# A change to a kernel

A Trainium2 kernel in raw Bass. Each change is traced through the code before it is run; then its result is given, and at the end why.

## The inputs

From the reference program:

~~~python
kernel_name = 'mk_seq_postln_d1_jaxref_r2_3c4de4'
_drawn_inputs = setup_inputs
def setup_inputs(seed: int=0):
    np.random.seed(seed)
    _w = jnp.asarray
    def _L0_attn_setup():
        import jax, jax.numpy as jnp
        import numpy as np
        B, S, D_IN, D_H = (8, 1024, 512, 512)
        LR = 0.01
        key = jax.random.key(seed)
        ks = jax.random.split(key, 6)
        return {'in_seq': jax.random.normal(ks[0], (B, S, D_IN), jnp.float32), 'theta_K': jax.random.normal(ks[1], (D_H, D_IN), jnp.float32) * 0.02, 'theta_V': jax.random.normal(ks[2], (D_H, D_IN), jnp.float32) * 0.02, 'theta_Q': jax.random.normal(ks[3], (D_H, D_IN), jnp.float32) * 0.02, 'W0': jax.random.normal(ks[4], (D_H, D_H), jnp.float32) * 0.02, 'b0': jnp.zeros((D_H,), jnp.float32)}
    _L0_attn_in = _L0_attn_setup()
    def _L0_ffn_setup():
        import jax, jax.numpy as jnp
        import numpy as np
        E = 8
        K = 2
        key = jax.random.key(seed)
        ks = jax.random.split(key, 8)
        B, T, d = (4, 1024, 512)
        h = 4 * d // E
        s = 0.02
        X = jax.random.normal(ks[0], (B, T, d), jnp.float32)
        routing_W = jax.random.normal(ks[1], (E, d), jnp.float32) * s
        expert_bias = jnp.zeros((E,), jnp.float32)
        sW1 = jax.random.normal(ks[2], (d, h), jnp.float32) * s
        sb1 = jnp.zeros((h,), jnp.float32)
        sW2 = jax.random.normal(ks[3], (h, d), jnp.float32) * s
        sb2 = jnp.zeros((d,), jnp.float32)
        rW1 = jax.random.normal(ks[4], (E, d, h), jnp.float32) * s
        rb1 = jnp.zeros((E, h), jnp.float32)
        rW2 = jax.random.normal(ks[5], (E, h, d), jnp.float32) * s
        rb2 = jnp.zeros((E, d), jnp.float32)
        return dict(X=X, routing_W=routing_W, expert_bias=expert_bias, sW1=sW1, sb1=sb1, sW2=sW2, sb2=sb2, rW1=rW1, rb1=rb1, rW2=rW2, rb2=rb2)
    _L0_ffn_in = _L0_ffn_setup()
    _d = {'L0_attn_in_seq': _L0_attn_in['in_seq'], 'L0_attn_theta_K': _L0_attn_in['theta_K'], 'L0_attn_theta_V': _L0_attn_in['theta_V'], 'L0_attn_theta_Q': _L0_attn_in['theta_Q'], 'L0_attn_W0': _L0_attn_in['W0'], 'L0_attn_b0': _L0_attn_in['b0'], 'L0_ffn_routing_W': _L0_ffn_in['routing_W'], 'L0_ffn_expert_bias': _L0_ffn_in['expert_bias'], 'L0_ffn_sW1': _L0_ffn_in['sW1'], 'L0_ffn_sb1': _L0_ffn_in['sb1'], 'L0_ffn_sW2': _L0_ffn_in['sW2'], 'L0_ffn_sb2': _L0_ffn_in['sb2'], 'L0_ffn_rW1': _L0_ffn_in['rW1'], 'L0_ffn_rb1': _L0_ffn_in['rb1'], 'L0_ffn_rW2': _L0_ffn_in['rW2'], 'L0_ffn_rb2': _L0_ffn_in['rb2']}
    _x0 = _d['L0_attn_in_seq']
    _d['L0_attn_in_seq'] = jax.random.normal(jax.random.fold_in(jax.random.key(seed), 1), (2, 4096, 512), dtype=_x0.dtype)
    del _x0
    return _d
def setup_inputs(seed=0):
    import zlib
    import numpy as np
    out = dict(_drawn_inputs(seed))
    spreads = {'L0_attn_b0': (0.0, 0.1),
     'L0_ffn_expert_bias': (0.0, 0.1),
     'L0_ffn_sb1': (0.0, 0.506),
     'L0_ffn_sb2': (0.0, 0.1),
     'L0_ffn_rb1': (0.0, 0.324),
     'L0_ffn_rb2': (0.0, 0.1)}
    factors = {'L0_attn_theta_K': 3.154, 'L0_attn_theta_V': 3.217}
    for name, (base, spread) in spreads.items():
        noise = np.random.default_rng([zlib.crc32(name.encode()), seed]).standard_normal(out[name].shape)
        drawn = base * np.exp(spread * noise) if base else spread * noise
        out[name] = jnp.asarray(drawn.astype(out[name].dtype))
    for name, factor in factors.items():
        out[name] = (out[name] * factor).astype(out[name].dtype)
    return out
~~~

## The kernel

This version passes the check below. Parts that the changes do not touch are left out, as marked.

~~~python
from contextlib import ExitStack
import numpy as np
import concourse.bass as bass
from concourse import mybir
F32 = mybir.dt.float32
F32R = mybir.dt.float32r
BF16 = mybir.dt.bfloat16
I32 = mybir.dt.int32
AX = mybir.AxisListType
ALU = mybir.AluOpType
ACT = mybir.ActivationFunctionType
P = 128
D = 512
KC = D // P
NB = 2
E = 8
H = 256
WC = 2 * KC * H + 2 * 2 * D
LRC = 0.01 * 2.0 / D
EPS = 1e-5
LEVELS = [2, 4, 8, 16, 32, 64]
class Count:
    def __init__(self, sem):
        self.sem, self.n, self.queue, self.waited = sem, 0, [], {}
    def wait(self, *tokens):
        for token in tokens:
            if token is None:
                continue
            sem, value = token
            if self.waited.get(id(sem), 0) < value:
                self.waited[id(sem)] = value
                self.queue.append(lambda e, sem=sem, value=value: e.wait_ge(sem, value))
    def run(self, f, done=True):
        if not done:
            self.queue.append(f)
            return None
        self.n += 1
        self.queue.append(lambda e: f(e).then_inc(self.sem, 1))
        return self.sem, self.n
    def replay(self, e):
        for f in self.queue:
            f(e)
class Loads:
    def __init__(self, sems):
        self.sems, self.counts, self.at = sems, [0] * len(sems), 0
    def start(self, queue, dst, src):
        i = self.at % len(self.sems)
        self.at += 1
        self.counts[i] += 16
        sem = self.sems[i]
        queue.wait((sem, self.counts[i] - 16) if self.counts[i] > 16 else None)
        queue.queue.append(lambda e: e.dma_start(dst, src).then_inc(sem, 16))
        return sem, self.counts[i]
    def all(self):
        return [(s, c) for s, c in zip(self.sems, self.counts) if c]
def groups_of(NT):
    sizes = GROUPS if sum(GROUPS) == NT else [NT - NT // 2, NT // 2]
    out, step, slot = [], 0, 0
    for n in sizes:
        tiles, slots = NB * n, 2 * NB * n + E
        out.append(dict(step=step, steps=n, tile=NB * step, tiles=tiles, slot=slot, slots=slots))
        step, slot = step + n, slot + slots
    return out, slot
def program(nc, a, out):
    NT = a["xT"].shape[0]
    groups, n_slots = groups_of(NT)
    NTL = NB * NT
    x1d = nc.dram_tensor("x1d", (NTL * P, D), F32, kind="Internal").ap()
    x1td = nc.dram_tensor("x1td", (NTL, P, KC, P), F32, kind="Internal").ap()
    zd = nc.dram_tensor("zd", (NTL, P, D), F32, kind="Internal").ap()
    xs = {g["step"]: nc.dram_tensor(f"xs{g['step']}", (g["slots"] * P, D), F32, kind="Internal").ap() for g in groups}
    ys = {g["step"]: nc.dram_tensor(f"ys{g['step']}", (g["slots"] * P, D), F32, kind="Internal").ap() for g in groups}
    bd = nc.dram_tensor("bd", (3, (E + 1) * (H + D)), BF16, kind="Internal").ap()
    ctx = ExitStack()
    with ctx:
        def sem(name):
            return ctx.enter_context(nc.semaphore(name))
        def sb(name, shape, dt=F32):
            return ctx.enter_context(nc.sbuf_tensor(name, [P] + shape, dt))
        def loads(name, n):
            return Loads([sem(f"{name}{i}") for i in range(n)])
        k = Kernel()
        k.nc, k.a, k.out, k.NT, k.NTL, k.groups, k.n_slots = nc, a, out, NT, NTL, groups, n_slots
        k.x1d, k.x1td, k.zd, k.xs, k.ys, k.bd = x1d, x1td, zd, xs, ys, bd
        k.pe, k.act, k.dve, k.pool, k.sp = (Count(sem(f"s_{n}")) for n in ("pe", "act", "dve", "pool", "sp"))
        k.d_const, k.d_x, k.d_xt = loads("d_const", 4), loads("d_x", 2), loads("d_xt", 2)
        k.d_x1, k.d_x1t = loads("d_x1", 4), loads("d_x1t", 4)
        k.d_zero, k.d_pad, k.d_again, k.d_scatter = loads("d_zero", 4), loads("d_pad", 2), loads("d_again", 2), loads("d_scatter", 4)
        k.d_w, k.d_sh, k.d_z, k.d_slot, k.d_y = loads("d_w", 4), loads("d_sh", 4), loads("d_z", 4), loads("d_slot", 4), loads("d_y", 4)
        k.d_zin, k.d_gather, k.d_out = loads("d_zin", 4), loads("d_gather", 4), loads("d_out", 4)
        k.banks = ctx.enter_context(nc.psum_tensor("banks", [P, 8, D], F32))
        k.done = {}
        k.ident = sb("ident", [P])
        k.smallc = sb("smallc", [128])
        k.LG = sb("LG", [max(g["tiles"] for g in groups), E])
        k.onesb, k.trib = sb("onesb", [P], BF16), sb("trib", [P], BF16)
        k.POS = sb("POS", [2, NTL, 1], I32)
        k.WT = sb("WT", [2, NTL])
        k.EX = sb("EX", [n_slots], I32)
        k.PAD = sb("PAD", [E, 1], I32)
        k.mhalf = sb("mhalf", [2])
        k.RG = sb("RG", [5 * D - D // 2])
        phase1(k)
        phase2(k)
        for d in (k.d_out, k.d_x1, k.d_x1t, k.d_z, k.d_y, k.d_zero):
            k.sp.wait(*d.all())
        block = ctx.enter_context(nc.Block())
        @block.tensor
        def _(e):
            k.pe.replay(e)
        @block.scalar
        def _(e):
            k.act.replay(e)
        @block.vector
        def _(e):
            k.dve.replay(e)
        @block.gpsimd
        def _(e):
            k.pool.replay(e)
        @block.sync
        def _(e):
            k.sp.replay(e)
class Kernel:
    def __init__(self):
        self.tasks, self.readers = 0, {}
    def need(self, *keys):
        return [self.done.get(x) for x in keys]
    def bank(self):
        i = self.tasks
        self.tasks += 1
        self.freed = self.readers.pop(i - 8, [])
        self.pe.wait(*self.freed)
        self.readers[i] = []
        return i, self.banks[:, i % 8, :]
    def mm(self, o, lhsT, rhs, start, stop, done=False):
        return self.pe.run(lambda e: e.matmul(o, lhsT, rhs, start=start, stop=stop, skip_group_check=True), done)
    def mm3(self, o, lhsT, rhs, start, stop, done=False):
        (lh, ll), (rh, rl) = lhsT, rhs
        self.mm(o, ll, rh, start, False)
        self.mm(o, lh, rl, False, False)
        return self.mm(o, lh, rh, False, stop, done)
def f32(ap):
    return ap.bitcast(F32)
def copy(eng, o, i, scale=1.0):
    return eng.run(lambda e: e.activation(o, i, ACT.Copy, scale=scale))
def tt(eng, o, a, b, op):
    return eng.run(lambda e: e.tensor_tensor(o, a, b, op))
def stt(eng, o, i, s, b, op0, op1):
    return eng.run(lambda e: e.scalar_tensor_tensor(out=o, in0=i, scalar=s, in1=b, op0=op0, op1=op1))
def phase1(k):
    a, NT, done, need, bank, readers, mm, mm3 = k.a, k.NT, k.done, k.need, k.bank, k.readers, k.mm, k.mm3
    pe, act, dve, pool, sp, nc = k.pe, k.act, k.dve, k.pool, k.sp, k.nc
    ctx = ExitStack()
    with ctx:
        def sb(name, shape, dt=F32):
            return ctx.enter_context(nc.sbuf_tensor(name, [P] + shape, dt))
        def pair(name, shape):
            return sb(name + "_hi", shape, F32R), sb(name + "_lo", shape, F32R)
        thK, thV, thQ = (pair(n, [KC, D]) for n in ("thK", "thV", "thQ"))
        S = [sb(f"S{b}", [KC, D]) for b in range(NB)]
        Sp = [pair(f"S{b}p", [KC, D]) for b in range(NB)]
        B = sb("B", [NB, D])
        X = sb("X", [NB, D])
        XT = sb("XT", [KC, NB, P])
        XTp = pair("XTp", [KC, NB, P])
        Kf = sb("Kf", [D])
        Kp = [pair(f"Kp{i}", [NB, D]) for i in range(2)]
        KQ = pair("KQ", [KC, NB, 3, P])
        V = sb("V", [NB, D])
        Pp = pair("Pp", [NB, D])
        Up = pair("Up", [NB, D])
        LT = sb("LT", [NB, P])
        MM = sb("MM", [2, NB, P])
        T1 = sb("T1", [NB, P])
        ATp = [pair(f"ATp{i}", [NB, P]) for i in range(2)]
        MTp = pair("MTp", [NB, P])
        st = sb("st", [NB, 6])
        mv = sb("mv", [NB, 2])
        sd = sb("sd", [NB, 2])
        XTo = sb("XTo", [KC, P])
        rw = sb("rw", [KC, E])
        onesr = sb("onesr", [P], F32R)
        ident = k.ident[:]
# ... lines 184 to 186 left out
        m1 = cst[:, 2:4, :]
        levb = sb("levb", [len(LEVELS), P], BF16)
        mlev = {s: levb[:, i, :] for i, s in enumerate(LEVELS)}
        router = Router(k)
# ... lines 191 to 202 left out
        def split_theta(n, w):
            act.wait(t_land[n])
            hi = copy(act, w[0][:], land[n][:])
            dve.wait(t_land[n], hi)
            lo = tt(dve, w[1][:], land[n][:], f32(w[0][:]), ALU.subtract)
            t_w[n] = (hi, lo)
# ... lines 209 to 218 left out
        done["lev"] = dve.run(lambda e: e.tensor_copy(levb[:].rearrange("p c n -> p (c n)"), k.RG[:, 0:n_lev]))
# ... lines 220 to 233 left out
        tb = [k.d_const.start(sp, B[:, b, :], a["b0"].broadcast_to([P, D])) for b in range(NB)]
# ... lines 235 to 238 left out
        def load_x(t):
            sp.wait(*need(("x1d", 2 * t - 2), ("x1d", 2 * t - 1), ("x1t", t - 1, 0), ("x1t", t - 1, 1)))
            done["X", t] = k.d_x.start(sp, X[:], a["x"][t])
        def load_xt(t):
            sp.wait(*need(("XThi", t - 1), ("XTlo", t - 1)))
            done["XT", t] = k.d_xt.start(sp, XT[:], a["xT"][t])
        def split_xt(t):
            for e in (act, pool):
                e.wait(*need(("XT", t), ("K", t - 1, 1), ("Q", t - 1), ("V", t - 1, 0), ("V", t - 1, 1)))
            done["XThi", t] = copy(act, XTp[0][:], XT[:])
            pool.wait(done["XThi", t])
            done["XTlo", t] = tt(pool, XTp[1][:], XT[:], f32(XTp[0][:]), ALU.subtract)
        def xt(dc, b):
            return XTp[0][:, dc, b, :], XTp[1][:, dc, b, :]
        def both(p, *i):
            return tuple(x[(slice(None),) + i] for x in p)
        def k_proj(t, b):
            i, o = bank()
            pe.wait(*need(("XThi", t), ("XTlo", t)), *t_w["thK"])
            for dc in range(KC):
                tok = mm3(o, xt(dc, b), both(thK, dc, slice(None)), dc == 0, dc == KC - 1, dc == KC - 1)
            done["K", t, b] = tok
            hi, lo = Kp[t % 2]
            act.wait(tok, *need(("Kt", t - b, 1 - b), ("S", t - 2, b, KC - 1, "pe")))
            done["Kf", t, b] = copy(act, Kf[:], o)
            done["Khi", t, b] = copy(act, hi[:, b, :], o)
            dve.wait(done["Khi", t, b])
            done["Klo", t, b] = tt(dve, lo[:, b, :], o, f32(hi[:, b, :]), ALU.subtract)
            readers[i] = [done["Khi", t, b], done["Klo", t, b]]
        def v_proj(t, b):
            i, o = bank()
            pe.wait(*need(("XThi", t), ("XTlo", t)), *t_w["thV"])
            for dc in range(KC):
                tok = mm3(o, xt(dc, b), both(thV, dc, slice(None)), dc == 0, dc == KC - 1, dc == KC - 1)
            done["V", t, b] = tok
            act.wait(tok, *need(("Pf", t - 1, b)))
            done["Vf", t, b] = copy(act, V[:, b, :], o)
            readers[i] = [done["Vf", t, b]]
        def vb(t, b):
            pool.wait(*need(("Vf", t, b), ("B", t, b)))
            done["VB", t, b] = tt(pool, V[:, b, :], V[:, b, :], B[:, b, :], ALU.subtract)
        def k_turn(t, b):
            i, o = bank()
            pe.wait(done["Kf", t, b], done["ident"])
            for ec in range(KC):
                tok = pe.run(lambda e, ec=ec: e.transpose(o[:, ec * P:(ec + 1) * P], Kf[:, ec * P:(ec + 1) * P], ident), ec == KC - 1)
            done["Kt", t, b] = tok
            ov = o.rearrange("p (e n) -> p e n", e=KC)
            act.wait(tok, done["P", t - 1, b] if t else None, *need(("A", t - 1)))
            done["KThi", t, b] = copy(act, KQ[0][:, :, b, 1, :], ov, -1.0)
            dve.wait(done["KThi", t, b])
            done["KTlo", t, b] = stt(dve, KQ[1][:, :, b, 1, :], ov, -1.0, f32(KQ[0][:, :, b, 1, :]), ALU.mult, ALU.subtract)
            readers[i] = [done["KThi", t, b], done["KTlo", t, b]]
        def q_proj(t, h):
            i, o = bank()
            pe.wait(*need(("XThi", t), ("XTlo", t)), *t_w["thQ"])
            for j in range(2):
                ec = 2 * h + j
                for dc in range(KC):
                    tok = mm3(o[:, j * 256:(j + 1) * 256], both(thQ, dc, slice(ec * P, (ec + 1) * P)),
                              both(XTp, dc), dc == 0, dc == KC - 1, dc == KC - 1)
            done["Q", t] = tok
            ov = o.rearrange("p (e b n) -> p e b n", e=2, b=NB)
            dst = [x[:, 2 * h:2 * h + 2, :, 2 * (t % 2), :] for x in KQ]
            act.wait(tok, *need(("O", t - 2, 0), ("O", t - 2, 1), ("A", t - 2)))
            hi = copy(act, dst[0], ov)
            dve.wait(hi)
            lo = tt(dve, dst[1], ov, f32(dst[0]), ALU.subtract)
            done["Qhi", t, h], done["Qlo", t, h] = hi, lo
            readers[i] = [hi, lo]
        def scores(t):
            i, o = bank()
            pe.wait(*need(*[(n, t, b) for n in ("KThi", "KTlo", "Qhi", "Qlo") for b in range(NB)]))
            for b in range(NB):
                for ec in range(KC):
                    tok = mm3(o[:, b * 256:(b + 1) * 256], both(KQ, ec, b, 1, slice(None)),
                              tuple(x[:, ec, b, t % 2:t % 2 + 2, :].rearrange("p k n -> p (k n)") for x in KQ),
                              ec == 0, ec == KC - 1, ec == KC - 1)
            done["A", t] = tok
            ov = o.rearrange("p (b k n) -> p b k n", b=NB, k=2)
            g, kq = ov[:, :, 1 - t % 2, :], ov[:, :, t % 2, :]
            dve.wait(tok, t_cst, done["ident"], *need(("N", t - 1, 64), ("T", t - 1, 64), ("MTlo", t - 1), ("MThi", t - 1)))
            bc = [P, NB, P]
            done["LT", t] = stt(dve, LT[:], g, 1.0, mLT.unsqueeze(1).to_broadcast(bc), ALU.add, ALU.mult)
            for j in range(2):
                m = stt(dve, MM[:, j, :, :], g, 1.0, m1[:, j, :].unsqueeze(1).to_broadcast(bc), ALU.add, ALU.mult)
            af = stt(dve, kq, kq, -1.0, mAT.unsqueeze(1).to_broadcast(bc), ALU.add, ALU.mult)
            dve.wait(m)
            mmv = MM[:].rearrange("p k b n -> p (k b) n")
            done["M", t, 2] = tt(dve, mmv, mmv, ident.unsqueeze(1).to_broadcast([P, 2 * NB, P]), ALU.add)
            hi, lo = ATp[t % 2]
            act.wait(af, *need(("O", t - 2, 0), ("O", t - 2, 1)))
            done["AThi", t] = copy(act, hi[:], kq)
            dve.wait(af, done["AThi", t])
            done["ATlo", t] = tt(dve, lo[:], kq, f32(hi[:]), ALU.subtract)
            readers[i] = [done["AThi", t], done["ATlo", t]]
        def inv_t(t, s):
            i, o = bank()
            pe.wait(*need(("M", t, s), ("LT", t)))
            for b in range(NB):
                tok = mm(o[:, b * P:(b + 1) * P], LT[:, b, :], MM[:, 0, b, :], True, True, b == 1)
            done["T", t, s] = tok
            dve.wait(tok, done["lev"], *need(("N", t, s // 2)))
            ov = o[:, 0:256].rearrange("p (b n) -> p b n", b=NB)
            done["T1", t, s] = tt(dve, T1[:], ov, mlev[s].unsqueeze(1).to_broadcast([P, NB, P]), ALU.mult)
            readers[i] = [done["T1", t, s]]
        def inv_n(t, s):
            i, o = bank()
            pe.wait(done["T1", t, s])
            last = s == 64
            for b in range(NB):
                if not last:
                    mm(o[:, b * P:(b + 1) * P], MM[:, 1, b, :], T1[:, b, :], True, True)
                tok = mm(o[:, (2 + b) * P:(3 + b) * P], T1[:, b, :], MM[:, 1, b, :], True, True, b == 1)
            done["N", t, s] = tok
            dve.wait(tok, done["M", t, s])
            if not last:
                mmv = MM[:].rearrange("p k b n -> p (k b n)")
                done["M", t, 2 * s] = tt(dve, mmv, mmv, o, ALU.subtract)
                readers[i] = [done["M", t, 2 * s]]
                return
            mt = MM[:, 1, :, :].rearrange("p b n -> p (b n)")
            m = tt(dve, mt, mt, o[:, 256:512], ALU.subtract)
            readers[i] = [m]
            hi, lo = (x[:].rearrange("p b n -> p (b n)") for x in MTp)
            act.wait(m, *need(("U", t - 1, 0), ("U", t - 1, 1)))
            done["MThi", t] = copy(act, hi, mt)
            dve.wait(m, done["MThi", t])
            done["MTlo", t] = tt(dve, lo, mt, f32(hi), ALU.subtract)
        def p_part(t, b):
            i, o = bank()
            pe.wait(*need(("KThi", t, b), ("KTlo", t, b)))
            for ec in range(KC):
                pe.wait(*need(("Shi", t, b, ec), ("S", t, b, ec)))
                tok = mm3(o, both(KQ, ec, b, 1, slice(None)), both(Sp[b], ec, slice(None)), ec == 0, ec == KC - 1, ec == KC - 1)
            done["P", t, b] = tok
            dve.wait(tok, done["VB", t, b])
            done["Pf", t, b] = tt(dve, o, o, V[:, b, :], ALU.add)
            act.wait(done["Pf", t, b], *need(("U", t - 1, b)))
            done["Phi", t, b] = copy(act, Pp[0][:, b, :], o)
            dve.wait(done["Pf", t, b], done["Phi", t, b])
            done["Plo", t, b] = tt(dve, Pp[1][:, b, :], o, f32(Pp[0][:, b, :]), ALU.subtract)
            readers[i] = [done["Phi", t, b], done["Plo", t, b]]
        def u_part(t, b):
            i, o = bank()
            pe.wait(*need(("Phi", t, b), ("Plo", t, b), ("MThi", t), ("MTlo", t)))
            tok = mm3(o, both(MTp, b, slice(None)), both(Pp, b, slice(None)), True, True, True)
            done["U", t, b] = tok
            act.wait(tok, *need(("dB", t - 1, b)))
            done["Uhi", t, b] = copy(act, Up[0][:, b, :], o, LRC)
            dve.wait(done["Uhi", t, b])
            done["Ulo", t, b] = stt(dve, Up[1][:, b, :], o, LRC, f32(Up[0][:, b, :]), ALU.mult, ALU.subtract)
            readers[i] = [done["Uhi", t, b], done["Ulo", t, b]]
        def o_part(t, b):
            i, o = bank()
            pe.wait(*need(("Qhi", t, 0), ("Qhi", t, 1), ("Qlo", t, 0), ("Qlo", t, 1)))
            for ec in range(KC):
                mm3(o, both(KQ, ec, b, 2 * (t % 2), slice(None)), both(Sp[b], ec, slice(None)), ec == 0, False)
            pe.wait(*need(("AThi", t), ("ATlo", t), ("Uhi", t, b), ("Ulo", t, b)))
            tok = mm3(o, both(ATp[t % 2], b, slice(None)), both(Up, b, slice(None)), False, True, True)
            done["O", t, b] = tok
            dve.wait(tok, done["XB", t])
            done["R", t, b] = tt(dve, X[:, b, :], o, X[:, b, :], ALU.add)
            readers[i] = [done["R", t, b]]
            dve.wait(done["R", t, b])
            z = dve.run(lambda e: e.bn_stats(st[:, b, :], X[:, b, :]))
            dve.wait(z)
            z = dve.run(lambda e: e.bn_aggr(mv[:, b, :], st[:, b, :]))
            pool.wait(z, done["half"])
            z = pool.run(lambda e: e.tensor_scalar(sd[:, b, 0:1], mv[:, b, 1:2], EPS, None, ALU.add))
            pool.wait(z)
            done["rs", t, b] = tt(pool, sd[:, b, 1:2], sd[:, b, 0:1], k.mhalf[:, 0:1], ALU.pow)
        def norm(t, b):
            dve.wait(done["rs", t, b])
            z = dve.run(lambda e: e.tensor_scalar(X[:, b, :], X[:, b, :], mv[:, b, 0:1], sd[:, b, 1:2], ALU.subtract, ALU.mult))
            done["x1", t, b] = z
            sp.wait(z)
            n = NB * t + b
            done["x1d", n] = k.d_x1.start(sp, k.x1d[n * P:(n + 1) * P, :], X[:, b, :])
        def turn_x1(t, b):
            n = NB * t + b
            i, o = bank()
            pe.wait(done["x1", t, b])
            for dc in range(KC):
                tok = pe.run(lambda e, dc=dc: e.transpose(o[:, dc * P:(dc + 1) * P], X[:, b, dc * P:(dc + 1) * P], ident), dc == KC - 1)
            done["x1t", t, b] = tok
            act.wait(tok, *need(("x1td", n - 1), ("lg", n - 1)))
            done["XTo", n] = copy(act, XTo[:].rearrange("p c n -> p (c n)"), o)
            readers[i] = [done["XTo", n]]
            sp.wait(done["XTo", n])
            done["x1td", n] = k.d_x1t.start(sp, k.x1td[n], XTo[:])
        def logits(t, b):
            n = NB * t + b
            g = next(g for g in k.groups if g["step"] <= t < g["step"] + g["steps"])
            i, o = bank()
            pe.wait(t_rw, done["XTo", n])
            for dc in range(KC):
                tok = mm(o[:, 0:E], XTo[:, dc, :], rw[:, dc, :], dc == 0, dc == KC - 1, dc == KC - 1)
            done["lg", n] = tok
            dve.wait(tok, *need(("Zs", t - 1)))
            done["LG", n] = dve.run(lambda e: e.tensor_copy(k.LG[:, n - g["tile"], :], o[:, 0:E]))
            readers[i] = [done["LG", n]]
        def xb(t):
            pool.wait(*need(("X", t), ("B", t, 0), ("B", t, 1)))
            done["XB", t] = tt(pool, X[:], X[:], B[:], ALU.add)
        def s_part(t, b, ec):
            i, o = bank()
            hi, lo = Kp[t % 2]
            w = slice(ec * P, (ec + 1) * P)
            pe.wait(*need(("Khi", t, b), ("Klo", t, b), ("Uhi", t, b), ("Ulo", t, b)))
            tok = mm3(o, (hi[:, b, w], lo[:, b, w]), both(Up, b, slice(None)), True, True, True)
            done["S", t, b, ec, "pe"] = tok
            dve.wait(tok, *need(("Shi", t, b, ec), ("S", t, b, ec)))
            m = tt(dve, S[b][:, ec, :], S[b][:, ec, :], o, ALU.add)
            readers[i] = [m]
            act.wait(m, done["O", t, b])
            done["Shi", t + 1, b, ec] = copy(act, Sp[b][0][:, ec, :], S[b][:, ec, :])
            pool.wait(m, done["Shi", t + 1, b, ec])
            done["S", t + 1, b, ec] = tt(pool, Sp[b][1][:, ec, :], S[b][:, ec, :], f32(Sp[b][0][:, ec, :]), ALU.subtract)
        def b_part(t, b):
            i, o = bank()
            pe.wait(done["ones"], *need(("Uhi", t, b), ("Ulo", t, b)))
            mm(o, onesr[:], Up[1][:, b, :], True, False)
            tok = mm(o, onesr[:], Up[0][:, b, :], False, True, True)
            done["dB", t, b] = tok
            dve.wait(tok, done["XB", t], done["VB", t, b], *need(("B", t, b)))
            done["B", t + 1, b] = tt(dve, B[:, b, :], B[:, b, :], o, ALU.add)
            readers[i] = [done["B", t + 1, b]]
        def inverse(t):
            r = []
            for s in LEVELS:
                r += [lambda s=s: inv_t(t, s), lambda s=s: inv_n(t, s)]
            return r
        k.later, k.route = [], []
        k.router = router
        def run(*parts):
            for f in parts:
                if f is not None:
                    f()
                    router.tick(4)
        def front(t, inv):
            if t >= NT:
                return
            run(lambda: k_proj(t, 0), lambda: k_turn(t, 0), lambda: k_proj(t, 1), lambda: k_turn(t, 1),
                lambda: q_proj(t, 0), lambda: q_proj(t, 1), lambda: scores(t), lambda: v_proj(t, 0), lambda: v_proj(t, 1))
        front(0, None)
        if NT > 1:
            load_xt(1)
            split_xt(1)
        if NT > 2:
            load_xt(2)
        inv = inverse(0)
        run(*inv[:9])
        inv = inv[9:]
        router.clear()
        for b in range(NB):
            vb(0, b)
        for t in range(NT):
            n = t + 1
            more = n < NT
            xb(t)
            run(lambda: p_part(t, 0), inv[0], lambda: p_part(t, 1), inv[1])
            if more:
                run(lambda: k_proj(n, 0))
            run(inv[2])
            if more:
                run(lambda: k_turn(n, 0), lambda: k_proj(n, 1))
            run(lambda: u_part(t, 0), lambda: u_part(t, 1))
            if more:
                run(lambda: k_turn(n, 1), lambda: q_proj(n, 0))
            run(lambda: o_part(t, 0))
            if more:
                run(lambda: q_proj(n, 1))
            run(lambda: norm(t, 0), lambda: o_part(t, 1))
            if more:
                run(lambda: scores(n), lambda: v_proj(n, 0))
                inv = inverse(n)
            else:
                inv = [None] * 12
            run(inv[0])
            if more:
                run(lambda: v_proj(n, 1))
            run(lambda: norm(t, 1), inv[1], lambda: s_part(t, 0, 0), lambda: b_part(t, 0), lambda: s_part(t, 0, 1), inv[2],
                lambda: s_part(t, 0, 2), lambda: s_part(t, 0, 3), inv[3],
                lambda: s_part(t, 1, 0), lambda: b_part(t, 1), lambda: s_part(t, 1, 1), inv[4],
                lambda: s_part(t, 1, 2), lambda: s_part(t, 1, 3), inv[5], lambda: turn_x1(t, 0), inv[6],
                lambda: logits(t, 0), inv[7], lambda: turn_x1(t, 1), inv[8], lambda: logits(t, 1))
            inv = inv[9:]
            if more:
                vb(n, 0)
                vb(n, 1)
                load_x(n)
            if t + 2 < NT:
                split_xt(t + 2)
            if t + 3 < NT:
                load_xt(t + 3)
# ... lines 535 to 548 left out
def bias_parts(k, a):
# ... lines 550 to 553 left out
    part = k.RG[0:r, 2 * w:2 * w + w // 2].bitcast(BF16)
    sp.wait(k.done["lev"], k.done["ones"], k.done["onesb"])
    t = k.d_const.start(sp, x, a["bias"])
    yield
    for i in range(3):
        src = x if i == 0 else rest
# ... lines 560 to 562 left out
        if i < 2:
            dve.wait(tt(dve, rest, src, part, ALU.subtract))
        sp.wait(z)
        t = k.d_const.start(sp, k.bd[i, :].rearrange("(x n) -> x n", n=w), part)
# ... lines 567 to 569 left out
class Router:
    def __init__(self, k):
        self.k = k
        T = max(g["tiles"] for g in k.groups)
        NS = max(g["slots"] for g in k.groups)
        at = [0]
        def take(n):
            at[0] += n
            return k.RG[:, at[0] - n:at[0]]
        def grid(a, b):
            return take(a * b).rearrange("p (a b) -> p a b", b=b)
        self.Z, self.U, self.V, self.A, self.O1, self.O2 = (grid(T, E) for _ in range(6))
        self.SEL = take(T * E // 2).bitcast(BF16).rearrange("p (a b) -> p a b", b=E)
        self.TOT, self.INC = grid(E, T), grid(E, T)
        self.M = take(T)
# ... lines 585 to 589 left out
        self.top = at[0]
        self.last = None
        self.steps = []
    def tick(self, n):
        for _ in range(n):
            if self.steps:
                if next(self.steps[0], "end") == "end":
                    self.steps.pop(0)
    def clear(self):
        k = self.k
        k.pool.wait(k.done["lev"], k.done["ones"], k.done["onesb"])
        z = k.pool.run(lambda e: e.memset(self.again, 0.0))
        k.done["zero"] = z
        k.sp.wait(z)
        for g in k.groups:
            for j in range(g["slots"] - E, g["slots"]):
                k.d_zero.start(k.sp, k.xs[g["step"]][j * P:(j + 1) * P, :], self.again)
    def route(self, g):
        k, c = self.k, self.c
        dve, act, pool, pe, need, done = k.dve, k.act, k.pool, k.pe, k.need, k.done
        T, n0, NS = g["tiles"], g["tile"], g["slots"]
        Z, U, V, A, O1, O2, SEL = (x[:, 0:T, :] for x in (self.Z, self.U, self.V, self.A, self.O1, self.O2, self.SEL))
        M = self.M[:, 0:T]
# ... lines 613 to 616 left out
        full = [P, T, E]
        chain = [self.last]
        def row(x):
            return x.unsqueeze(1).to_broadcast(full)
        def col(x):
            return x.unsqueeze(2).to_broadcast(full)
        def step(f):
            dve.wait(chain[0])
            chain[0] = dve.run(f)
            return chain[0]
        dve.wait(*need("small", ("LG", n0 + T - 1)))
        done["Zs", g["step"] + g["steps"] - 1] = step(lambda e: e.tensor_tensor(Z, k.LG[:, 0:T, :], row(bias), ALU.add))
        yield
# ... lines 630 to 647 left out
        yield
        step(lambda e: e.reciprocal(V, V))
        yield
        step(lambda e: e.tensor_tensor(A, A, V, ALU.mult))
        yield
        step(lambda e: e.tensor_tensor(A, A, U, ALU.mult))
        yield
        z = step(lambda e: e.scalar_tensor_tensor(out=A, in0=Z, scalar=0.0, in1=A, op0=ALU.max, op1=ALU.add))
        yield
        pool.wait(z, done["half"])
        z = pool.run(lambda e: e.tensor_tensor(A, A, k.mhalf[:, 1:2].unsqueeze(2).to_broadcast(full), ALU.pow))
        dve.wait(z)
        def best(i, oh):
            w = k.WT[:, i, n0:n0 + T]
            step(lambda e: e.tensor_reduce(w, A, AX.X, ALU.max))
            yield
            step(lambda e: e.tensor_tensor(U, A, col(w), ALU.is_equal))
            yield
            step(lambda e: e.tensor_tensor(U, U, row(rev), ALU.mult))
            yield
            step(lambda e: e.tensor_reduce(M, U, AX.X, ALU.max))
            yield
            step(lambda e: e.tensor_tensor(oh, row(rev), col(M), ALU.is_equal))
            yield
            if i == 0:
                step(lambda e: e.scalar_tensor_tensor(out=A, in0=oh, scalar=-3e38, in1=A, op0=ALU.mult, op1=ALU.add))
                yield
        yield from best(0, O1)
        yield from best(1, O2)
        z = step(lambda e: e.tensor_tensor(SEL, O1, O2, ALU.add))
        yield
        i, o = k.bank()
        pe.wait(z, done["onesb"])
        selv = SEL.rearrange("p t e -> p (t e)")
        k.mm(o[:, 0:T * E], k.trib[:], selv, True, True)
        tok = k.mm(o[:, 256:256 + T * E], k.onesb[:], selv, True, True, True)
        dve.wait(tok)
        TOT, INC = self.TOT[:, :, 0:T], self.INC[:, :, 0:T]
        step(lambda e: e.tensor_copy(V, o[:, 0:T * E].rearrange("p (t e) -> p t e", e=E)))
        yield
        z = step(lambda e: e.tensor_copy(TOT, o[:, 256:256 + T * E].rearrange("p (t e) -> p e t", e=E)))
        yield
        k.readers[i] = [z]
        dve.wait(z)
        ones_t = k.onesb[:, 0:T]
# ... lines 693 to 722 left out
        k.readers[j] = [step(lambda e: e.tensor_reduce(exf, cmp, AX.X, ALU.add))]
        yield
        done["EX", g["slot"]] = step(lambda e: e.tensor_scalar(k.EX[:, g["slot"]:g["slot"] + NS], exf, float(E - 1), None, ALU.min))
        yield
        step(lambda e: e.tensor_tensor(INC, INC, TOT, ALU.subtract))
        yield
        step(lambda e: e.tensor_tensor(INC, INC, c["off"][:].unsqueeze(2).to_broadcast([P, E, T]), ALU.add))
        yield
        z = step(lambda e: e.tensor_tensor(V, V, INC.rearrange("p e t -> p t e"), ALU.add))
        yield
        def slot_of(i, oh):
            step(lambda e: e.tensor_tensor(U, oh, V, ALU.mult))
            yield
            step(lambda e: e.tensor_reduce(M, U, AX.X, ALU.add))
            yield
            step(lambda e: e.tensor_copy(k.POS[:, i, n0:n0 + T, 0], M))
            yield
        yield from slot_of(0, O1)
        yield from slot_of(1, O2)
        z = chain[0]
        done["POS", g["step"]] = z
        pool.wait(done["pad"], *k.d_zero.all(), *k.d_scatter.all())
        pool.wait(*k.d_again.all())
        z = pool.run(lambda e: e.memset(self.again, 0.0))
        pool.wait(z)
        tok = []
        for x in range(E):
            tok.append(self.indirect(k.d_pad, k.xs[g["step"]], k.PAD[:, x, :], self.again, bound=NS * P - 1))
            yield
        done["padded", g["step"]] = tok[-2:]
        self.last = chain[0]
        k.later += [(g, n) for n in range(g["tile"], g["tile"] + g["tiles"])]
    def indirect(self, stream, dst, idx, src, bound=None, gather=False):
        i = stream.at % len(stream.sems)
        stream.at += 1
        sem = stream.sems[i]
        if stream.counts[i]:
            self.k.pool.wait((sem, stream.counts[i]))
        stream.counts[i] += 16
        off = bass.IndirectOffsetOnAxis(ap=idx, axis=0)
        more = {} if bound is None else dict(bounds_check=bound, oob_is_err=False)
        if gather:
            self.k.pool.queue.append(lambda e: e.indirect_dma_start(dst, None, src, off, **more).then_inc(sem, 16))
        else:
            self.k.pool.queue.append(lambda e: e.indirect_dma_start(dst, off, src, None, **more).then_inc(sem, 16))
        return sem, stream.counts[i]
    def scatter(self, g, n):
        k = self.k
        k.sp.wait(k.done["x1d", n], *k.done.get(("scattered", n - 1), []), *k.done["padded", g["step"]])
        t = k.d_again.start(k.sp, self.again, k.x1d[n * P:(n + 1) * P, :])
        k.pool.wait(t, k.done["POS", g["step"]], *k.done["padded", g["step"]])
        k.done["scattered", n] = [self.indirect(k.d_scatter, k.xs[g["step"]], k.POS[:, j, n, :], self.again) for j in range(2)]
def phase2(k):
    a, done, need, bank, readers, mm, mm3 = k.a, k.done, k.need, k.bank, k.readers, k.mm, k.mm3
# ... lines 777 to 779 left out
    with ctx:
        def sb(name, shape, dt=F32):
            return ctx.enter_context(nc.sbuf_tensor("b_" + name, [P] + shape, dt))
        W = sb("W", [(E + 1) * WC], F32R)
        BC = H + D
# ... lines 785 to 788 left out
        HF = [sb(f"HF{i}", [H]) for i in range(2)]
        Hp = [(sb(f"HH{i}", [H], F32R), sb(f"HL{i}", [H], F32R)) for i in range(2)]
        G = [[k.RG[:, (2 * j + i) * D:(2 * j + i + 1) * D] for i in range(2)] for j in range(2)]
# ... lines 792 to 799 left out
        def split_w(x, q):
            i = n_split[0]
            n_split[0] += 1
            tmp = wtmp[i % 2]
            sp.wait(*need(("wlo", i - 2)))
            t = k.d_w.start(sp, tmp[:], a["we"][x, :, q * D:(q + 1) * D])
            hi = x * WC + (q // 2) * 2048 + (q % 2) * D
            act.wait(t)
            done["whi", i] = copy(act, W[:, hi:hi + D], tmp[:])
            dve.wait(t, done["whi", i])
            done["wlo", i] = tt(dve, W[:, hi + 1024:hi + 1024 + D], tmp[:], f32(W[:, hi:hi + D]), ALU.subtract)
            done["w", x] = done["wlo", i]
# ... lines 812 to 841 left out
        def turn(i):
# ... lines 843 to 845 left out
            if kind == "slot":
# ... lines 847 to 851 left out
                done["turn", i] = tok
                act.wait(tok, *need(("up", i - 2)))
                done["XH", i] = copy(act, hi[:], o)
                dve.wait(done["XH", i])
                done["XL", i] = tt(dve, lo[:], o, f32(hi[:]), ALU.subtract)
                readers[b] = [done["XH", i], done["XL", i]]
            else:
                act.wait(done["XN", i], *need(("up", i - 2)))
                done["XH", i] = copy(act, hi[:], src[:])
                dve.wait(done["XN", i], done["XH", i])
                done["XL", i] = tt(dve, lo[:], src[:], f32(hi[:]), ALU.subtract)
                done["turn", i] = done["XL", i]
        def up(i):
            kind, n, g = items[i]
            b, o = bank()
# ... lines 867 to 930 left out
        def load_x1(i):
            kind, n, g = items[i]
            if kind == "shared":
                sp.wait(*need(("Yd", i - 3)))
                done["XR", i] = k.d_sh.start(sp, Y[i % 3][:], k.x1d[n * P:(n + 1) * P, :])
        combined = [0]
        stores = []
        def store():
            kind, i, n = stores.pop(0)
            if kind == "z":
                sp.wait(done["Y", i])
                done["Yd", i] = done["z", n] = k.d_z.start(sp, k.zd[n], Y[i % 3][:])
            else:
                sp.wait(done["o", i])
                done["od", i] = k.d_out.start(sp, k.out[n % NB, (n // NB) * P:(n // NB + 1) * P, :], Zt[i % 3][:])
        def fetch(n, g):
            c = combined[0]
            combined[0] += 1
            sp.wait(done["z", n], *need(("od", c - 3)), *[done["w", x] for x in range(E)])
            tz = k.d_zin.start(sp, Zt[c % 3][:], k.zd[n])
            pool.wait(*done["ys", g["step"]], *need(("sum", c - 2)), *k.d_scatter.all(), router.last)
            tg = [router.indirect(k.d_gather, G[j][c % 2], k.POS[:, j, n, :], k.ys[g["step"]], gather=True) for j in range(2)]
            return n, c, tz, tg
        def add(n, c, tz, tg):
            i = c % 3
            z = Zt[i]
            dve.wait(tz, tg[0], done["POS", g["step"]])
            s = stt(dve, z[:], G[0][c % 2], k.WT[:, 0, n:n + 1], z[:], ALU.mult, ALU.add)
            dve.wait(s, tg[1])
            s = stt(dve, z[:], G[1][c % 2], k.WT[:, 1, n:n + 1], z[:], ALU.mult, ALU.add)
            done["sum", c] = s
            dve.wait(s)
            s = dve.run(lambda e: e.bn_stats(st[:, i, :], z[:]))
            dve.wait(s)
            s = dve.run(lambda e: e.bn_aggr(mv[:, i, :], st[:, i, :]))
            pool.wait(s)
            s = pool.run(lambda e: e.tensor_scalar(sd[:, i, 0:1], mv[:, i, 1:2], EPS, None, ALU.add))
            pool.wait(s)
            s = tt(pool, sd[:, i, 1:2], sd[:, i, 0:1], k.mhalf[:, 0:1], ALU.pow)
            return n, c, s
        def scale(n, c, s):
            i = c % 3
            z = Zt[i]
            dve.wait(s)
            done["o", c] = dve.run(lambda e: e.tensor_scalar(z[:], z[:], mv[:, i, 0:1], sd[:, i, 1:2], ALU.subtract, ALU.mult))
            stores.append(("o", c, n))
        fetched, added = [], []
        def combine():
            if added:
                scale(*added.pop(0))
            if fetched:
                added.append(add(*fetched.pop(0)))
            if todo:
                fetched.append(fetch(*todo.pop(0)))
        N = len(items)
# ... lines 986 to 1020 left out
NCST = 4
GROUPS = [12, 12, 8]
def constants():
    i = np.arange(P)
    r, c = i[:, None], i[None, :]
    up, low = (r < c), (r > c)
    def lev(s, a, b):
        return (a // s == b // s + 1) & ((a // s) % 2 == 1)
    m = [up * LRC, (r <= c) * -1.0, -LRC * lev(1, r, c), -LRC * lev(1, c, r)]
    levels = np.concatenate([lev(s, r, c) * 1.0 for s in LEVELS] + [np.ones((P, P)), up * 1.0], 1)
    return np.ascontiguousarray(np.stack(m, 1).astype(np.float32)), levels.astype(np.float32)
def kernel(**inputs):
    import concourse.bacc as _bacc
    from concourse.bass_utils import run_bass_kernel_spmd as _run
    def lay(w):
        return np.ascontiguousarray(np.asarray(w).reshape(KC, P, -1).transpose(1, 0, 2))
    x = np.asarray(inputs["L0_attn_in_seq"])
    nb, S, _ = x.shape
    NT = S // P
    cst, lev = constants()
    arrays = {
        "x": np.ascontiguousarray(x.reshape(nb, NT, P, D).transpose(1, 2, 0, 3)),
        "xT": np.ascontiguousarray(x.reshape(nb, NT, P, KC, P).transpose(1, 4, 3, 0, 2)),
        "thK": lay(np.asarray(inputs["L0_attn_theta_K"]).T),
        "thV": lay(np.asarray(inputs["L0_attn_theta_V"]).T),
        "thQ": lay(np.asarray(inputs["L0_attn_theta_Q"]).T),
        "S0": lay(np.asarray(inputs["L0_attn_W0"]).T),
        "b0": np.ascontiguousarray(np.asarray(inputs["L0_attn_b0"]).reshape(1, D)),
        "cst": cst,
        "lev": lev,
        "ident": np.eye(P, dtype=np.float32),
        "rw": lay(np.asarray(inputs["L0_ffn_routing_W"]).T),
    }
    w1 = np.concatenate([np.asarray(inputs["L0_ffn_rW1"]), np.asarray(inputs["L0_ffn_sW1"])[None]])
    w2 = np.concatenate([np.asarray(inputs["L0_ffn_rW2"]), np.asarray(inputs["L0_ffn_sW2"])[None]])
    arrays["we"] = np.ascontiguousarray(np.concatenate([
        w1.reshape(E + 1, KC, P, H).transpose(0, 2, 1, 3).reshape(E + 1, P, KC * H),
        w2.reshape(E + 1, 2, P, D).transpose(0, 2, 1, 3).reshape(E + 1, P, 2 * D)], 2))
    b1 = np.concatenate([np.asarray(inputs["L0_ffn_rb1"]), np.asarray(inputs["L0_ffn_sb1"])[None]])
    b2 = np.concatenate([np.asarray(inputs["L0_ffn_rb2"]), np.asarray(inputs["L0_ffn_sb2"])[None]])
    arrays["bias"] = np.ascontiguousarray(np.concatenate([b1, b2], 1))
    small = np.zeros((P, 128), np.float32)
    small[:, 0:E] = np.asarray(inputs["L0_ffn_expert_bias"])[None]
    small[:, E:2 * E] = E - np.arange(E)
    small[:, 3 * E] = np.arange(P)
    small[:, 32:40] = 1.0
    small[:, 64:] = np.arange(64)
    arrays["small"] = small
    nc = _bacc.Bacc("TRN2", target_bir_lowering=False, num_devices=1)
    arrays = {f"in_{n}": v for n, v in arrays.items()}
    args = {n[3:]: nc.dram_tensor(n, v.shape, mybir.dt.from_np(v.dtype), kind="ExternalInput").ap() for n, v in arrays.items()}
    out = nc.dram_tensor("out", (nb, S, D), F32, kind="ExternalOutput").ap()
    program(nc, args, out)
    r = _run(nc, [arrays], core_ids=[0])
    return r.results[0]["out"]
~~~

## The check

Each version is built for the chip and then run in the instruction-level simulator with its race detector on. The run must end, and the outputs must be finite and agree with the reference within bounds. A version can fail by a data race, a semaphore race, a deadlock, NaN or inf, wrong values, a read of memory that it has not written, or a refusal by the build. The simulator fills memory that was never written with NaN and refuses most reads of bytes that still belong to an earlier tile. The race detector takes semaphore waits and drains, with what follows from them, as order. Queue order serves between TensorE's matmuls and transposes, except in the row-tile case below; on another engine it does not order a compute instruction's write after an earlier compute instruction's read, whatever the distance. It also counts as data races, when nothing orders them, two engines on one PSUM bank and 32-partition quadrant, reads included; two matmuls from different row tiles of one tiling mode into one bank and quadrant; and two Pool instructions in which different Q7 cores both read or both write the same 16 partitions, the cores being counted from each operand's start partition. A wait on an engine's compute instruction covers its earlier compute instructions. Most reads of SBUF or PSUM bytes last written under another tensor's name are refused, padding included.

## Change 1, to the kernel above

~~~diff
--- before.py
+++ after.py
@@ -171,7 +171,7 @@
         Up = pair("Up", [NB, D])
         LT = sb("LT", [NB, P])
         MM = sb("MM", [2, NB, P])
-        T1 = sb("T1", [NB, P])
+        T1 = [sb(f"T1{i}", [NB, P]) for i in range(2)]
         ATp = [pair(f"ATp{i}", [NB, P]) for i in range(2)]
         MTp = pair("MTp", [NB, P])
         st = sb("st", [NB, 6])
@@ -332,33 +332,48 @@
             dve.wait(af, done["AThi", t])
             done["ATlo", t] = tt(dve, lo[:], kq, f32(hi[:]), ALU.subtract)
             readers[i] = [done["AThi", t], done["ATlo", t]]
+        def halves(x, s, odd):
+            return x.rearrange("p (c two n) -> p c two n", two=2, n=s)[:, :, odd, :]
+        def clear_t(t, s):
+            j = LEVELS.index(s)
+            pool.wait(*need(("N", t, LEVELS[j - 2]) if j >= 2 else ("N", t - 1, LEVELS[j + 4])))
+            done["T0", t, s] = pool.run(lambda e: e.memset(T1[j % 2][:], 0.0))
         def inv_t(t, s):
             i, o = bank()
+            tb = T1[LEVELS.index(s) % 2]
             pe.wait(*need(("M", t, s), ("LT", t)))
             for b in range(NB):
-                tok = mm(o[:, b * P:(b + 1) * P], LT[:, b, :], MM[:, 0, b, :], True, True, b == 1)
+                tok = mm(o[:, b * 64:(b + 1) * 64], LT[:, b, :], halves(MM[:, 0, b, :], s, 0), True, True, b == 1)
             done["T", t, s] = tok
-            dve.wait(tok, done["lev"], *need(("N", t, s // 2)))
-            ov = o[:, 0:256].rearrange("p (b n) -> p b n", b=NB)
-            done["T1", t, s] = tt(dve, T1[:], ov, mlev[s].unsqueeze(1).to_broadcast([P, NB, P]), ALU.mult)
-            readers[i] = [done["T1", t, s]]
+            dve.wait(tok, done["lev"], done["T0", t, s])
+            dst = halves(tb[:].rearrange("p b n -> p (b n)"), s, 0)
+            src = o[:, 0:P].rearrange("p (c n) -> p c n", n=s)
+            mask = mlev[s].rearrange("p (c n) -> p c n", n=s)
+            done["T1", t, s] = [tt(dve, dst, src, mask, ALU.mult)]
+            readers[i] = done["T1", t, s]
         def inv_n(t, s):
             i, o = bank()
-            pe.wait(done["T1", t, s])
+            tb = T1[LEVELS.index(s) % 2]
+            pe.wait(*done["T1", t, s])
             last = s == 64
             for b in range(NB):
                 if not last:
-                    mm(o[:, b * P:(b + 1) * P], MM[:, 1, b, :], T1[:, b, :], True, True)
-                tok = mm(o[:, (2 + b) * P:(3 + b) * P], T1[:, b, :], MM[:, 1, b, :], True, True, b == 1)
+                    mm(o[:, b * 64:(b + 1) * 64], MM[:, 1, b, :], halves(tb[:, b, :], s, 0), True, True)
+                tok = mm(o[:, P + b * 64:P + (b + 1) * 64], tb[:, b, :], halves(MM[:, 1, b, :], s, 1), True, True, b == 1)
             done["N", t, s] = tok
             dve.wait(tok, done["M", t, s])
             if not last:
-                mmv = MM[:].rearrange("p k b n -> p (k b n)")
-                done["M", t, 2 * s] = tt(dve, mmv, mmv, o, ALU.subtract)
-                readers[i] = [done["M", t, 2 * s]]
+                flat = MM[:].rearrange("p k b n -> p (k b n)")
+                z = []
+                for k2, odd in ((0, 0), (1, 1)):
+                    part = halves(flat[:, k2 * 256:(k2 + 1) * 256], s, odd)
+                    z.append(tt(dve, part, part, o[:, k2 * P:(k2 + 1) * P].rearrange("p (c n) -> p c n", n=s), ALU.subtract))
+                done["M", t, 2 * s] = z[-1]
+                readers[i] = z[-1:]
                 return
             mt = MM[:, 1, :, :].rearrange("p b n -> p (b n)")
-            m = tt(dve, mt, mt, o[:, 256:512], ALU.subtract)
+            part = halves(mt, s, 1)
+            m = tt(dve, part, part, o[:, P:2 * P].rearrange("p (c n) -> p c n", n=s), ALU.subtract)
             readers[i] = [m]
             hi, lo = (x[:].rearrange("p b n -> p (b n)") for x in MTp)
             act.wait(m, *need(("U", t - 1, 0), ("U", t - 1, 1)))
@@ -467,7 +482,8 @@
         def inverse(t):
             r = []
             for s in LEVELS:
-                r += [lambda s=s: inv_t(t, s), lambda s=s: inv_n(t, s)]
+                clear_t(t, s) if s in LEVELS[:2] else None
+                r += [lambda s=s: inv_t(t, s), lambda s=s: (inv_n(t, s), clear_t(t, 4 * s) if 4 * s <= 64 else None)]
             return r
         k.later, k.route = [], []
         k.router = router
@@ -497,32 +513,18 @@
             n = t + 1
             more = n < NT
             xb(t)
-            run(lambda: p_part(t, 0), inv[0], lambda: p_part(t, 1), inv[1])
-            if more:
-                run(lambda: k_proj(n, 0))
-            run(inv[2])
-            if more:
-                run(lambda: k_turn(n, 0), lambda: k_proj(n, 1))
-            run(lambda: u_part(t, 0), lambda: u_part(t, 1))
-            if more:
-                run(lambda: k_turn(n, 1), lambda: q_proj(n, 0))
-            run(lambda: o_part(t, 0))
-            if more:
-                run(lambda: q_proj(n, 1))
-            run(lambda: norm(t, 0), lambda: o_part(t, 1))
-            if more:
-                run(lambda: scores(n), lambda: v_proj(n, 0))
-                inv = inverse(n)
-            else:
-                inv = [None] * 12
-            run(inv[0])
-            if more:
-                run(lambda: v_proj(n, 1))
-            run(lambda: norm(t, 1), inv[1], lambda: s_part(t, 0, 0), lambda: b_part(t, 0), lambda: s_part(t, 0, 1), inv[2],
-                lambda: s_part(t, 0, 2), lambda: s_part(t, 0, 3), inv[3],
-                lambda: s_part(t, 1, 0), lambda: b_part(t, 1), lambda: s_part(t, 1, 1), inv[4],
-                lambda: s_part(t, 1, 2), lambda: s_part(t, 1, 3), inv[5], lambda: turn_x1(t, 0), inv[6],
-                lambda: logits(t, 0), inv[7], lambda: turn_x1(t, 1), inv[8], lambda: logits(t, 1))
+            new = inverse(n) if more else [None] * 12
+            def nxt(f, *args):
+                return (lambda: f(*args)) if more else None
+            run(lambda: p_part(t, 0), inv[0], lambda: p_part(t, 1), nxt(k_proj, n, 0), inv[1], nxt(k_turn, n, 0),
+                nxt(k_proj, n, 1), inv[2], nxt(k_turn, n, 1), nxt(q_proj, n, 0), lambda: u_part(t, 0), lambda: u_part(t, 1),
+                nxt(q_proj, n, 1), lambda: o_part(t, 0), nxt(scores, n), lambda: norm(t, 0), lambda: o_part(t, 1),
+                nxt(v_proj, n, 0), new[0], lambda: norm(t, 1), nxt(v_proj, n, 1), new[1],
+                lambda: s_part(t, 0, 0), lambda: s_part(t, 0, 1), new[2], lambda: s_part(t, 0, 2), lambda: s_part(t, 0, 3), new[3],
+                lambda: s_part(t, 1, 0), lambda: s_part(t, 1, 1), new[4], lambda: s_part(t, 1, 2), lambda: s_part(t, 1, 3), new[5],
+                lambda: b_part(t, 0), lambda: b_part(t, 1), lambda: turn_x1(t, 0), new[6],
+                lambda: logits(t, 0), lambda: turn_x1(t, 1), new[7], lambda: logits(t, 1), new[8])
+            inv = new
             inv = inv[9:]
             if more:
                 vb(n, 0)
@@ -654,9 +656,6 @@
         yield
         z = step(lambda e: e.scalar_tensor_tensor(out=A, in0=Z, scalar=0.0, in1=A, op0=ALU.max, op1=ALU.add))
         yield
-        pool.wait(z, done["half"])
-        z = pool.run(lambda e: e.tensor_tensor(A, A, k.mhalf[:, 1:2].unsqueeze(2).to_broadcast(full), ALU.pow))
-        dve.wait(z)
         def best(i, oh):
             w = k.WT[:, i, n0:n0 + T]
             step(lambda e: e.tensor_reduce(w, A, AX.X, ALU.max))
@@ -676,6 +675,7 @@
         yield from best(1, O2)
         z = step(lambda e: e.tensor_tensor(SEL, O1, O2, ALU.add))
         yield
+        t_top = z
         i, o = k.bank()
         pe.wait(z, done["onesb"])
         selv = SEL.rearrange("p t e -> p (t e)")
@@ -736,6 +736,12 @@
             step(lambda e: e.tensor_reduce(M, U, AX.X, ALU.add))
             yield
             step(lambda e: e.tensor_copy(k.POS[:, i, n0:n0 + T, 0], M))
+            yield
+        for x in range(0, T, 8):
+            w = k.WT[:, :, n0 + x:n0 + min(x + 8, T)]
+            pool.wait(t_top, done["half"])
+            done["WT", g["step"]] = tt(pool, w, w, k.mhalf[:, 1:2].unsqueeze(2).to_broadcast([P, 2, min(8, T - x)]), ALU.pow)
+            yield
             yield
         yield from slot_of(0, O1)
         yield from slot_of(1, O2)
@@ -950,11 +956,11 @@
             tz = k.d_zin.start(sp, Zt[c % 3][:], k.zd[n])
             pool.wait(*done["ys", g["step"]], *need(("sum", c - 2)), *k.d_scatter.all(), router.last)
             tg = [router.indirect(k.d_gather, G[j][c % 2], k.POS[:, j, n, :], k.ys[g["step"]], gather=True) for j in range(2)]
-            return n, c, tz, tg
-        def add(n, c, tz, tg):
+            return n, c, tz, tg, g
+        def add(n, c, tz, tg, g):
             i = c % 3
             z = Zt[i]
-            dve.wait(tz, tg[0], done["POS", g["step"]])
+            dve.wait(tz, tg[0], done["WT", g["step"]])
             s = stt(dve, z[:], G[0][c % 2], k.WT[:, 0, n:n + 1], z[:], ALU.mult, ALU.add)
             dve.wait(s, tg[1])
             s = stt(dve, z[:], G[1][c % 2], k.WT[:, 1, n:n + 1], z[:], ALU.mult, ALU.add)
@@ -1027,7 +1033,8 @@
     def lev(s, a, b):
         return (a // s == b // s + 1) & ((a // s) % 2 == 1)
     m = [up * LRC, (r <= c) * -1.0, -LRC * lev(1, r, c), -LRC * lev(1, c, r)]
-    levels = np.concatenate([lev(s, r, c) * 1.0 for s in LEVELS] + [np.ones((P, P)), up * 1.0], 1)
+    even = [np.flatnonzero(i // s % 2 == 0) for s in LEVELS]
+    levels = np.concatenate([lev(s, r, c)[:, np.tile(j, NB)] * 1.0 for s, j in zip(LEVELS, even)] + [np.ones((P, P)), up * 1.0], 1)
     return np.ascontiguousarray(np.stack(m, 1).astype(np.float32)), levels.astype(np.float32)
 def kernel(**inputs):
     import concourse.bacc as _bacc
~~~

### Trace

1. Hunks in order.
 - `T1` becomes two buffers [P, NB, P] fp32 (SBUF, +1 KiB per partition).
 - `halves` and `clear_t` are new: a Pool memset of `T1[j % 2]`. `inv_t` and `inv_n` now use half columns of MM, T1 and the bank, with a compact mask.
 - `inverse` queues `clear_t` for levels 2 and 4 as it is called, and for level 4s after `inv_n` at s.
 - The main loop is reordered, and `inverse(n)` moves to the top of iteration t.
 - `route`: the pow on A is dropped, `t_top` is kept, and pow is done on WT in slices of 8 tiles.
 - `fetch` and `add` carry g, and the wait goes from POS to WT.
 - `levels` has compact columns, 64 per batch, twice.

2. Mask and bank shapes. For s=2, `even` has 64 columns; `np.tile(j, NB)` gives 128, so the level block is still 128 wide and `levb` keeps its shape. `dst` is `halves` of 256 flat columns with n=2: c=64, giving [P, 64, 2]. `src` and `mask` are 128 columns with n=2: [P, 64, 2]. For s=64: dst [P, 2, 64], src [P, 2, 64]. Column b*64+x of the bank is even column x of batch b, the order of the tiled mask. The sizes agree.

3. Matmul operands. `halves(MM[:, 0, b, :], s, 0)` gives 64 moving elements for an output of 64 columns. The stationary operands `LT[:, b, :]`, `MM[:, 1, b, :]` and `tb[:, b, :]` are full 128 columns. The last one reads odd columns of T1, which only the memset writes, so it relies on zeros there. The bank in `inv_n` holds 0:128 for k=0 and 128:256 for k=1, matching `o[:, k2 * P:(k2 + 1) * P]`. For s=64 only 128:256 is written, and only that is read.

4. MM updates. Two DVE subtractions touch k=0 even and k=1 odd halves, disjoint bytes; the key holds `z[-1]`, and a wait on an instruction covers its earlier ones. Both follow `tok`, the last matmul reading MM. `readers[i] = z[-1:]` frees the bank after both. This closes.

5. Buffer use by level. LEVELS indices: 2→0, 4→1, 8→2, 16→3, 32→4, 64→5. So T1[0] serves 2, 8, 32 and T1[1] serves 4, 16, 64. Within a tile, `clear_t(t, 8)` comes after `inv_n(t, 2)` is traced and waits on N(t,2), which is then a real token. `clear_t(t, 32)` waits on N(t,8) and `clear_t(t, 64)` on N(t,16), likewise real. The DVE write waits `done["T0", t, s]`. The middle trips are ordered.

6. First two levels of the next tile: is the token present when `clear_t(n, 2)` asks for it? Its wait is `need(("N", t - 1, LEVELS[j + 4]))`, that is N(n-1, 32) for j=0 and N(n-1, 64) for j=1. `need` is `self.done.get(x)`, which gives None for a missing key, and `Count.wait` does `if token is None: continue`. For tile 0 nothing precedes, so None is correct there.

7. Iteration t=0, n=1. Before the loop, `run(*inv[:9])` runs entries 0 to 8: T2, N2, T4, N4, T8, N8, T16, N16, T32. Left are N32, T64, N64 as `inv[0]`, `inv[1]`, `inv[2]`. At the top of the loop comes `xb(0)`, then `new = inverse(n)`, which calls `clear_t(1, 2)` and `clear_t(1, 4)` at once. Keys ("N", 0, 32) and ("N", 0, 64) are set only inside the later `run(lambda: p_part(t, 0), inv[0], ...)`. Both lookups give None; neither memset gets a wait.

8. Does something earlier on the Pool queue stand in for them? Pool's last waits there are N(0,16) from `clear_t(0, 64)`, the zero memset's constants, Vf(0,b) with B in `vb`, and X with B in `xb`. V(0,b) was projected in `front(0, None)`, before any inverse level. None of these follows the DVE write T1(0,32), which itself waits on T(0,32), nor the matmuls N(0,32). The printed part of the router ticks queues nothing on Pool that would follow N(0,32): its steps are traced from LG values of a whole group, which tile 0 has not produced.

9. Consequence for T1[0]. The DVE writes T1(0,32) into T1[0]; PE reads it in `inv_n(0, 32)` after `pe.wait(*done["T1", t, s])`, a wait on DVE alone. The Pool memset for (1,2) writes the same bytes, unordered with both. If it lands between them, N32 multiplies zeros, so values are at stake as well.

10. T1[1]. Pool queue has memset (0,64), later memset (1,4). The DVE write T1(0,64) waits only for the (0,64) memset, an earlier count, and N(0,64) reads after that. Memset (1,4) is unordered with both. The same repeats each iteration up to t=NT-2, since after the loop step `inv = new[9:]` again leaves N32, T64, N64 for the following top.

11. Reordered loop otherwise. `k_turn(n, 0)` precedes `k_proj(n, 1)`, so Kf is free by Kt(n,0). `scores(n)` comes after N(t,64) and after both `u_part` calls, so its MM and LT waits are real. `b_part` sits after `s_part`; the next `Uhi` waits dB and `vb(n, b)` waits B(n,b). No cycle shows in these.

12. Router. `best` now compares A before the pow; WT and A hold the same un-powered values, so `is_equal` still works, and if the unprinted exponent is a positive root the order is kept. Pow on WT waits `t_top`, which follows all DVE reads of WT in that group. [P, 2, 8] slices cover T=24 and T=16 exactly. `add` waits `done["WT", ...]`, whose last token is the last slice. POS is read by the gather; `fetch` keeps `router.last` for Pool. Lines of `route` are left out, but these bytes are followed.

13. Weighing. The unwaited memsets are present on every schedule, because the missing keys are fixed at trace time. The race detector would meet T1[0] in the first iteration, before any output is compared. Wrong values rank second, as they depend on when the memset lands. Forecast: a data race between Pool's `clear_t(1, 2)` memset and the DVE write or PE read of T1 for level 32 of tile 0.

Verdict before the run: it fails with a data race (chance of passing: 3 in 100).

### Result

The version was refused by the build.

~~~text
AssertionError: ran out of SBUF while allocating tensor levb (dt.bfloat16[128, 6, 128]); need 1536B, have 1216B (base=228128, top=229344)
  line 1080, in kernel: program(nc, args, out)
  line 103, in program: phase1(k)
  line 188, in phase1: levb = sb("levb", [len(LEVELS), P], BF16)
  line 156, in sb: return ctx.enter_context(nc.sbuf_tensor(name, [P] + shape, dt))
~~~

## Trying a fix

`levb` holds 6 * 128 bf16 values, 1536 bytes per partition, but only 229344 - 228128 = 1216 remain. `T1 = [sb(f"T1{i}", [NB, P]) for i in range(2)]` set this off: the extra `T1` takes 2 * 128 * 4 = 1024 bytes; without it 2240 were free. Freeing merely 320 might starve later, left-out allocations, so the repair returns all 1024. `Kf` is idle between `k_turn(n, 1)` and the next tile's `k_proj`, exactly while levels 2, 8 and 32 use `T1[0]`; its first half can serve, keeping two buffers. This needs waits in both directions. Steps 6 to 10 also show early clears asking for absent N tokens; those clears must be queued with level 2's `inv_t`, when the tokens exist.

~~~diff
--- before.py
+++ after.py
@@ -172,5 +172,5 @@
         LT = sb("LT", [NB, P])
         MM = sb("MM", [2, NB, P])
-        T1 = [sb(f"T1{i}", [NB, P]) for i in range(2)]
+        T1 = [Kf[:, 0:NB * P].rearrange("p (b n) -> p b n", b=NB), sb("T1", [NB, P])[:]]
         ATp = [pair(f"ATp{i}", [NB, P]) for i in range(2)]
         MTp = pair("MTp", [NB, P])
@@ -260,5 +260,5 @@
             done["K", t, b] = tok
             hi, lo = Kp[t % 2]
-            act.wait(tok, *need(("Kt", t - b, 1 - b), ("S", t - 2, b, KC - 1, "pe")))
+            act.wait(tok, *need(("Kt", t - b, 1 - b), ("N", t - 1, 32), ("S", t - 2, b, KC - 1, "pe")))
             done["Kf", t, b] = copy(act, Kf[:], o)
             done["Khi", t, b] = copy(act, hi[:, b, :], o)
@@ -337,6 +337,6 @@
         def clear_t(t, s):
             j = LEVELS.index(s)
-            pool.wait(*need(("N", t, LEVELS[j - 2]) if j >= 2 else ("N", t - 1, LEVELS[j + 4])))
-            done["T0", t, s] = pool.run(lambda e: e.memset(T1[j % 2][:], 0.0))
+            pool.wait(*need(("N", t, LEVELS[j - 2]) if j >= 2 else ("N", t - 1, LEVELS[j + 4]), ("Kt", t, 1)))
+            done["T0", t, s] = pool.run(lambda e: e.memset(T1[j % 2], 0.0))
         def inv_t(t, s):
             i, o = bank()
@@ -347,5 +347,5 @@
             done["T", t, s] = tok
             dve.wait(tok, done["lev"], done["T0", t, s])
-            dst = halves(tb[:].rearrange("p b n -> p (b n)"), s, 0)
+            dst = halves(tb.rearrange("p b n -> p (b n)"), s, 0)
             src = o[:, 0:P].rearrange("p (c n) -> p c n", n=s)
             mask = mlev[s].rearrange("p (c n) -> p c n", n=s)
@@ -483,6 +483,6 @@
             r = []
             for s in LEVELS:
-                clear_t(t, s) if s in LEVELS[:2] else None
-                r += [lambda s=s: inv_t(t, s), lambda s=s: (inv_n(t, s), clear_t(t, 4 * s) if 4 * s <= 64 else None)]
+                r += [lambda s=s: ([clear_t(t, x) for x in LEVELS[:2]] if s == 2 else None, inv_t(t, s)),
+                      lambda s=s: (inv_n(t, s), clear_t(t, 4 * s) if 4 * s <= 64 else None)]
             return r
         k.later, k.route = [], []
~~~

Phase 1 allocates as many bytes as before the change, so `levb` fits. Clears now run after the last `Kt` of their tile and after the previous tile's N tokens; `Kf` is rewritten only after N at level 32, traced before `k_proj(n, 0)`. Every new wait names an earlier traced event, so no cycle arises. Remaining risks are the reordered loop, strided half-column operands, and the moved pow with its left-out exponent. Chance of passing: 77 in 100.

The patched version passed the check.

The run confirms that the build fits and the check passes; it was not run on a chip, and neither the moved clears nor the new waits were tested alone. The patch cures the shortage and keeps two buffers and the half-column work. It gives up overlap: the memset of `T1[1]`, outside `Kf`, also waits for `Kt`. Another place is `levb`, whose mask holds each level twice through `np.tile(j, NB)`; held once it would take 768 bytes, though what left-out lines allocate after it is not printed. The patch also rests on no left-out line of `phase1` using `Kf`, for which the passing run is the only evidence.

## Why change 1 failed

The rule that decides is capacity: the Trainium skill's SBUF page gives 224 KiB per partition less 16 KiB of DMA scratch, about 208 KiB. Every `sb` and `pair` buffer of `phase1` is live together with the program-wide ones. The message's `top` of 229344 lies 32 bytes under 224 KiB, so its addresses appear to count the scratch as well. Before the change the single `T1` left room for the mask and 704 bytes after it. The compact mask was no part of the shortage, since it stays 128 columns wide per level.

On a chip. The build refuses this version, so no program exists and nothing reaches a chip.

The trace in hindsight. Step 1 recorded "+1 KiB per partition" for `T1`, and no step asked whether that fits. Steps 2 to 12 assumed a built program. The program-wide buffers come to 13192 bytes and those of `phase1` up to `onesr` to 196304; with `levb` that is 211032, about 1,800 short of about 212,800, which calls for an exact sum. `cst`, whose allocation is not printed, likely takes NCST × 128 × 4 = 2048, and then the sum goes over; the message reports 320.

The race of steps 6 to 10 was never run, because the build stopped first. The missing keys are real: `inverse(n)` is called before `inv[0]` sets ("N", 0, 32), so the early clears get no wait. The patched version queues these clears with `inv_t` of level 2, where the tokens exist, and it keeps the reordered loop.

Step 10 says the DVE write of level 64 waits only for its memset; `dve.wait(tok, done["lev"], done["T0", t, s])` also waits on the matmul. Step 13 ranked the faults without the build, which comes before any schedule.

To carry over. When a change adds or enlarges an SBUF buffer in a kernel whose printed allocations come close to 208 KiB per partition, add them up in bytes before tracing order; here 1 KiB decided it.
